# A change to a kernel

A Trainium2 kernel in Tile. Each change is traced through the code before it is run; then its result is given, and at the end why.

## The inputs

From the reference program:

~~~python
kernel_name = 'mk_xattn_ffn_d4_seqx_r8_631e70'
~~~

The reference program's inputs, by name, type and shape:

~~~text
x: float32 [64, 64, 128]
ctx_1024: float32 [64, 64, 128]
mask_Bx1xSxS2_ff0: float32 [64, 1, 64, 64]
L0_xattn_wq: float32 [128, 128]
L0_xattn_bq: float32 [128]
L0_xattn_wk: float32 [128, 128]
L0_xattn_bk: float32 [128]
L0_xattn_wv: float32 [128, 128]
L0_xattn_bv: float32 [128]
L0_xattn_wo: float32 [128, 128]
L0_xattn_bo: float32 [128]
L0_xattn_time_decay: float32 []
L0_ffn_router_w: float32 [8, 128]
L0_ffn_w1: float32 [8, 128, 512]
L0_ffn_w2: float32 [8, 512, 128]
L1_ffn_gate_w: float32 [8, 128]
L1_ffn_gate_b: float32 [8]
L1_ffn_W1: float32 [8, 128, 512]
L1_ffn_b1: float32 [8, 512]
L1_ffn_W2: float32 [8, 512, 128]
L1_ffn_b2: float32 [8, 128]
L2_xattn_wq: float32 [128, 16, 8]
L2_xattn_wk: float32 [128, 16, 8]
L2_xattn_wv: float32 [128, 16, 8]
L2_xattn_wo: float32 [16, 8, 128]
L2_ffn_weight: float32 [128, 128]
L2_ffn_bias: float32 [128]
L3_xattn_W_qa: float32 [8, 128, 128]
L3_xattn_b_qa: float32 [8, 128]
L3_xattn_W_ka: float32 [8, 128, 128]
L3_xattn_b_ka: float32 [8, 128]
L3_xattn_W_va: float32 [8, 128, 128]
L3_xattn_b_va: float32 [8, 128]
L3_xattn_W_qt: float32 [8, 128, 128]
L3_xattn_b_qt: float32 [8, 128]
L3_xattn_W_kt: float32 [8, 128, 128]
L3_xattn_b_kt: float32 [8, 128]
L3_xattn_W_vt: float32 [8, 128, 128]
L3_xattn_b_vt: float32 [8, 128]
L3_xattn_W_o: float32 [8, 128, 128]
L3_xattn_b_o: float32 [8, 128]
L3_xattn_W_ffn: float32 [8, 128, 128]
L3_xattn_b_ffn: float32 [8, 128]
L3_xattn_gamma: float32 [8, 128]
L3_xattn_beta: float32 [8, 128]
L3_xattn_gating_factor: float32 [8]
L3_ffn_scale: float32 [128]
L3_ffn_centroids: float32 [8, 128]
L3_ffn_up_w: float32 [8, 128, 512]
L3_ffn_down_w: float32 [8, 256, 128]
~~~

## The kernel

This version passes the check below. Parts that the changes do not touch are left out, as marked.

~~~python
from contextlib import ExitStack, nullcontext
import numpy as np
import concourse.bass as bass
import concourse.tile as tile
from concourse import mybir
from concourse._compat import with_exitstack
F32 = mybir.dt.float32
F16 = mybir.dt.float16
BF16 = mybir.dt.bfloat16
I32 = mybir.dt.int32
U32 = mybir.dt.uint32
AF = mybir.ActivationFunctionType
ALU = mybir.AluOpType
AX = mybir.AxisListType
PSUM = bass.MemoryType.PSUM
B, S, D = 64, 64, 128
NTOK = B * S
NT = NTOK // 128
NQ = NT // 4
P0 = 32768.0
P1 = 16.0
NEG = -998244352.0
VW = 18
class K:
    pass
class Pool:
    def __init__(self, p):
        self.p = p
        self.n = 0
    def __call__(self, shape, dt, tag, **kw):
        self.n += 1
        return self.p.tile(list(shape), dt, tag=tag, name=f"{tag}_{self.n}", **kw)
def bc(ap, axis, n):
    a = ap.unsqueeze(axis)
    shape = list(a.shape)
    shape[axis] = n
    return a.broadcast_to(tuple(shape))
def layer_norm(k, q, eps=1e-5, src=None, pool=None, tag="H", bufs=None):
    nc = k.nc
    st = k.sm([128, 4, 6], F32, "ln_st", bufs=4)
    for i in range(4):
        nc.vector.bn_stats(st[:, i, :], k.X[:, 4 * q + i, :] if src is None else src[:, i, :])
    w = k.sm([128, 7, 4], F32, "ln_w", bufs=4)
    nc.vector.tensor_tensor(w[:, 0], st[:, :, 1], st[:, :, 4], ALU.add)
    nc.vector.tensor_tensor(w[:, 1], st[:, :, 1], st[:, :, 4], ALU.subtract)
    nc.vector.tensor_tensor(w[:, 2], st[:, :, 2], st[:, :, 5], ALU.add)
    nc.vector.scalar_tensor_tensor(w[:, 3], w[:, 1], 0.25, w[:, 1], ALU.mult, ALU.mult)
    nc.vector.tensor_scalar(w[:, 2], w[:, 2], 1.0 / 128.0, eps, ALU.mult, ALU.add)
    nc.vector.tensor_tensor(w[:, 4], w[:, 2], w[:, 3], ALU.add)
    with k.tc.high_priority():
        nc.gpsimd.tensor_tensor(w[:, 5], w[:, 4], k.nhalf.broadcast_to((128, 4)), ALU.pow)
    nc.vector.scalar_tensor_tensor(w[:, 6], w[:, 0], -0.5, w[:, 5], ALU.mult, ALU.mult)
    H = (pool or k.hp)([128, 4, 128], F32, tag, bufs=bufs)
    for i in range(4):
        nc.scalar.activation(H[:, i, :], k.X[:, 4 * q + i, :] if src is None else src[:, i, :], AF.Identity,
                             bias=w[:, 6, i : i + 1], scale=w[:, 5, i : i + 1])
    return H
def transpose_quad(k, H, tag="HT", late=False):
    nc = k.nc
    ps = k.fy([128, 512], F32, "fy") if late else k.ps([128, 512], F32, "ps")
    for i in range(4):
        nc.tensor.transpose(ps[:, 128 * i : 128 * i + 128], H[:, i, :], k.id32)
    HT = k.wk([128, 512], F32, tag)
    nc.scalar.copy(HT, ps)
    return HT
def split16(k, E, src, scale, is_q):
    nc = k.nc
    v = src.rearrange("p t (h d) -> p (t h) d", h=16)
    e = E.rearrange("p t (h w d) -> p (t h) w d", h=16, w=3)
    hi = e[:, :, 0:2, :] if is_q else e[:, :, 0:3:2, :]
    lo = e[:, :, 2, :] if is_q else e[:, :, 1, :]
    nc.scalar.activation(hi, bc(v, 2, 2), AF.Copy, scale=scale)
    nc.vector.scalar_tensor_tensor(lo, v, scale, e[:, :, 0, :], ALU.mult, ALU.subtract)
def expand16(k, E, tag, bufs):
    nc = k.nc
    ps = k.ps([128, 4, 2, 128], F16, "ps")
    for t in range(2):
        for j in range(4):
            nc.tensor.transpose(ps[:96, j, t, :], E[:, t, 96 * j : 96 * j + 96], k.id16)
    ET = k.wk([128, 4, 2, 128], F16, tag, bufs=bufs)
    nc.scalar.copy(ET[:96], ps[:96])
    return ET
def values(k, grp, i):
    return k.VE[grp][i][:, : 4 * 8 * VW].rearrange("p (b h w) -> p b h w", b=4, h=8)
def value_block(k, grp, i, b, h):
    o = (b * 8 + h) * VW
    return k.VE[grp][i][:, o : o + 32]
def keys16(k, a, d):
    nc, L, q, grp = k.nc, a.L, a.q, a.grp
    u = 2 * q + d
    VE = values(k, grp, d)
    KE = k.wk([128, 2, 384], F16, "KE")
    if L == 1:
        C = k.wk([128, 2, 128], F32, "ctx")
        nc.sync.dma_start(C, k.d["ctx"][256 * u : 256 * u + 256].rearrange("(t p) d -> p t d", p=128))
        CV = k.wk([128, 4, 64], F32, "ctxv")
        nc.sync.dma_start(CV, k.d["ctxV"][:, 4 * u : 4 * u + 4, :])
        split16(k, KE, C, 1.0, False)
    else:
# ... lines 100 to 102 left out
        CT = a.CT[:, 256 * d : 256 * d + 256]
        W = k.W[L]
        kv = k.ps([128, 512], F32, "ps")
# ... lines 106 to 128 left out
    KT = expand16(k, KE, "KT", 2)
    KB = k.KB[grp][d]
# ... lines 131 to 133 left out
def query16(k, a, d):
    nc, L, q = k.nc, a.L, a.q
    if d == 0:
        a.H = layer_norm(k, q)
        if L != 1:
            a.HT = transpose_quad(k, a.H)
    QE = k.wk([128, 2, 384], F16, "QE")
    if L == 1:
        split16(k, QE, a.H[:, 2 * d : 2 * d + 2], 8.0 ** -0.5, True)
    else:
        W = k.W[L]
        qp = k.ps([128, 2, 128], F32, "ps")
        bias = k.bias.get("q%d" % L)
        if bias is not None:
            nc.tensor.matmul(qp.rearrange("p t e -> p (t e)"), lhsT=k.ones3, rhs=bc(bias, 1, 2), start=True, stop=False)
        for t in range(2):
            nc.tensor.matmul(qp[:, t], lhsT=a.HT[:, 256 * d + 128 * t : 256 * d + 128 * t + 128], rhs=W["q"],
                             start=(bias is None), stop=(bias is None or t == 1))
        split16(k, QE, qp, 8.0 ** -0.5, True)
    if L == 2:
        a.BP[d] = mask_parts(k, q, d)
    a.QT[d] = expand16(k, QE, "QT", 3)
def scores16(k, a, d):
    nc, L, QT, BP = k.nc, a.L, a.QT[d], a.BP[d]
    KB = k.KB[a.grp][d]
    mp = k.sm([128, 2, 16, 2], F16, "mp")
    mx = k.sm([128, 2, 16], F32, "mx")
    for t in range(2):
        if L == 1:
            z = k.wk([128, 16, 64], BF16, "z%d" % t)
            a.zs[d].append(z)
        for c in range(2):
            s1 = k.S([128, 512], F32, "S")
            for j in range(2):
                for b in range(2):
                    nc.tensor.matmul(s1[64 * b : 64 * b + 64, 256 * j : 256 * j + 256],
                                     lhsT=QT[:96, 2 * c + j, t, 64 * b : 64 * b + 64], rhs=KB[:96, 2 * c + j, 2 * t + b, :],
                                     start=(j == 0), stop=(L == 1 and j == 1))
            if L == 0:
                nc.tensor.matmul(s1, lhsT=k.istk2, rhs=bc(k.decay, 1, 8), start=False, stop=True)
            elif L == 2:
                for b in range(2):
                    nc.tensor.matmul(s1[64 * b : 64 * b + 64], lhsT=k.istk2[:, :64], rhs=bc(BP[:, 0, 2 * t + b, :], 1, 8),
                                     start=False, stop=True)
            sv = s1.rearrange("p (h c) -> p h c", h=8)
            if L == 1:
                zc = z[:, 8 * c : 8 * c + 8, :]
                nc.vector.scalar_tensor_tensor(zc, sv, 0.0, bc(k.ncausal, 1, 8), ALU.is_equal, ALU.max)
                nc.tensor.matmul(s1, lhsT=k.negid, rhs=zc.rearrange("p h c -> p (h c)"), start=False, stop=True, skip_group_check=True)
            nc.vector.tensor_reduce(mx[:, t, 8 * c : 8 * c + 8], sv, AX.X, ALU.max)
    w = k.sm([128, 2, 16], F32, "mw")
    nc.vector.tensor_scalar(mp[:, :, :, 0], mx, -1.0 / P0, None, ALU.mult)
    nc.vector.scalar_tensor_tensor(w, mp[:, :, :, 0], P0, mx, ALU.mult, ALU.add)
    nc.vector.tensor_scalar(mp[:, :, :, 1], w, -1.0 / P1, None, ALU.mult)
    mps = k.ps([32, 2, 128], F16, "ps")
    for t in range(2):
        nc.tensor.transpose(mps[:, t, :], mp[:, t].rearrange("p h w -> p (h w)"), k.id16)
    mT = k.sm([32, 2, 128], F16, "mT")
    nc.scalar.copy(mT, mps)
    for j in range(4):
        nc.sync.dma_start(QT[96:104, j], mT[8 * j : 8 * j + 8])
def finish16(k, a, d):
    nc, L, QT, BP = k.nc, a.L, a.QT[d], a.BP[d]
    KB = k.KB[a.grp][d]
    av = k.av([128, 2, 2, 2, 64], F32, "av")
    for t in range(2):
        for i in range(2):
# ... lines 201 to 215 left out
            PT = k.wk([128, 8, 64], F32, "PT", bufs=4)
            nc.scalar.activation(PT, sv, AF.Exp)
            for n, (p, b) in enumerate(hb):
                pp = p % 4
                nc.tensor.matmul(av[32 * pp : 32 * pp + 32, p // 4, t, b, :], lhsT=value_block(k, a.grp, d, 2 * t + b, p),
                                 rhs=PT[:, n, :], start=True, stop=True)
    T1 = k.wk([128, 2, 8, 32], F32, "T1")
    nc.vector.transpose(T1.rearrange("p i c w -> p (i c w)"), av.rearrange("p i t b c -> p (i t b c)"))
    rc = k.sm([128, 2, 8, 2], F32, "rc")
    nc.vector.reciprocal(rc, T1[:, :, :, 16:18])
    T2 = k.wk([128, 8, 2, 2, 8], F32, "T2")
    nc.vector.tensor_tensor(T2.rearrange("p c i h d -> p i c h d"), T1[:, :, :, 0:16].rearrange("p i c (h d) -> p i c h d", h=2),
                            bc(rc, 4, 8), ALU.mult)
    AT = k.wk([128, 2, 128], F32, "AT")
    nc.vector.transpose(AT.rearrange("p t n -> p (t n)"), T2.rearrange("p c i h d -> p (c i h d)"))
    attn_out(k, L, a.q, d, AT)
def attn_out(k, L, q, d, AT):
    nc = k.nc
    w = k.permid if L == 1 else k.W[L]["o"]
    b = k.bias.get("o%d" % L)
    op = k.av([128, 2, 128], F32, "av")
    if b is not None:
        nc.tensor.matmul(op.rearrange("p t e -> p (t e)"), lhsT=k.ones3, rhs=bc(b, 1, 2), start=True, stop=False)
    for t in range(2):
        nc.tensor.matmul(op[:, t], lhsT=AT[:, t, :], rhs=w, start=(b is None), stop=(b is None or t == 1))
    x = k.X[:, 4 * q + 2 * d : 4 * q + 2 * d + 2, :]
    nc.vector.tensor_tensor(x, x, op, ALU.add)
def mask_parts(k, q, d):
    nc = k.nc
    u = 2 * q + d
    M = k.l2([128, 2, 4, 64], F32, "mask")
    for h in range(2):
        nc.sync.dma_start(M[64 * h : 64 * h + 64], k.d["mask"][:, u])
    BP = k.wk([128, 2, 4, 64], F16, "BP", bufs=3)
    nc.gpsimd.tensor_scalar(M, M, -2.0e9, 2.0e9, ALU.max, ALU.min)
    nc.gpsimd.tensor_scalar(BP, M, 1.0 / P0, None, ALU.mult)
    W = k.l2([128, 2, 4, 64], F32, "maskw")
    nc.vector.scalar_tensor_tensor(W[64:], BP[64:], -P0, M[64:], ALU.mult, ALU.add)
    nc.scalar.activation(BP[64:], W[64:], AF.Copy, scale=1.0 / P1)
    return BP
def quantise(k, pool, x, n, ties):
    nc = k.nc
    xb = x.rearrange("p (b c) -> p b c", c=32)
    am = k.sm([128, n], F32, "qam")
    nc.vector.tensor_reduce(am, xb, AX.X, ALU.max, apply_absolute_value=True)
    sc = k.sm([128, n], F32, "qsc")
    nc.vector.tensor_scalar(sc, am, 1.0 / 7.5, 1e-30, ALU.mult, ALU.max)
    y = pool([128, n, 32], F32, "qy")
    rs = k.sm([128, n], F32, "qrs")
    nc.vector.reciprocal(rs, sc)
    nc.vector.tensor_tensor(y, xb, bc(rs, 2, 32), ALU.mult)
    e = pool([128, n, 32], F32, "qe")
    nc.vector.tensor_scalar(e.bitcast(I32), y.bitcast(I32), 0x7F800000, None, ALU.bitwise_and)
    c = pool([128, n, 32], F32, "qc")
    nc.vector.tensor_scalar(c, e, 1.0, 1.5 * 2.0 ** 20, ALU.max, ALU.mult)
    r = pool([128, n, 32], F32, "qr")
    nc.vector.tensor_tensor(r, y, c, ALU.add)
    nc.vector.tensor_tensor(r, r, c, ALU.subtract)
# ... lines 274 to 281 left out
def setup_quant(k):
    nc = k.nc
    w = k.tp([128, 128], F32, "wq2f")
    nc.sync.dma_start(w, k.d["wquant"])
    y = quantise(k, k.tp, w, 4, True)
    ps = k.ps([128, 128], F32, "ps")
    nc.tensor.transpose(ps, y.rearrange("p b c -> p (b c)"), k.id32)
    k.WQ = k.cp([128, 128], F32, "wqT")
    nc.vector.tensor_copy(k.WQ, ps)
def quant_linear(k, q):
    nc = k.nc
    H = layer_norm(k, q, pool=k.l2, tag="Hq")
    for d in range(2):
        y = quantise(k, k.l2, H[:, 2 * d : 2 * d + 2].rearrange("p t d -> p (t d)"), 8, False)
        yv = y.rearrange("p (t b) c -> p t (b c)", b=4)
        ps = k.fy([128, 256], F32, "fy")
        for t in range(2):
            nc.tensor.transpose(ps[:, 128 * t : 128 * t + 128], yv[:, t], k.id32)
        HT = k.l2([128, 256], F32, "HTq")
# ... lines 301 to 307 left out
def rope_split(k, E, s, ps, scale, is_q):
    nc = k.nc
    r = k.wk([128, 2, 128], F32, "z0")
    u = k.wk([128, 2, 64, 2], F32, "z1")
    pv = ps.rearrange("p t (c w) -> p t c w", w=2)
    sn = k.sin.rearrange("p (c w) -> p c w", w=2)
    nc.vector.tensor_tensor(r, ps, bc(k.cos, 1, 2), ALU.mult)
    nc.vector.tensor_tensor(u[:, :, :, 0], pv[:, :, :, 1], bc(sn[:, :, 0], 1, 2), ALU.mult)
    nc.vector.tensor_tensor(u[:, :, :, 1], pv[:, :, :, 0], bc(sn[:, :, 1], 1, 2), ALU.mult)
    nc.gpsimd.tensor_tensor(r, r, u.rearrange("p t c w -> p t (c w)"), ALU.add)
    e = E.rearrange("p t (h s w d) -> p (t h) s w d", h=8, s=2, w=3)[:, :, s]
    rv = r.rearrange("p t (h d) -> p (t h) d", h=8)
    hi = e[:, :, 0:2, :] if is_q else e[:, :, 0:3:2, :]
    lo = e[:, :, 2, :] if is_q else e[:, :, 1, :]
    nc.scalar.activation(hi, bc(rv, 2, 2), AF.Copy, scale=scale)
    nc.vector.scalar_tensor_tensor(lo, rv, scale, e[:, :, 0, :], ALU.mult, ALU.subtract)
def expand3(k, E, tag, bufs):
    nc = k.nc
    ET = k.wk([128, 8, 2, 128], F16, tag, bufs=bufs)
    for t in range(2):
        ps = k.ps([128, 8, 128], F16, "ps")
        for j in range(8):
            nc.tensor.transpose(ps[:96, j, :], E[:, t, 96 * j : 96 * j + 96], k.id16)
        nc.scalar.copy(ET[:96, :, t, :], ps[:96])
    return ET
def linear3(k, T, n, names, bias, late=False):
    nc = k.nc
    ps = k.fy([128, n, 128], F32, "fy") if late else k.ps([128, n, 128], F32, "ps")
    nc.tensor.matmul(ps.rearrange("p t e -> p (t e)"), lhsT=k.ones3, rhs=bc(k.bias[bias], 1, n), start=True, stop=False)
    for t in range(n):
        nc.tensor.matmul(ps[:, t], lhsT=T[:, 128 * t : 128 * t + 128], rhs=k.ffn3 if names == "ffn" else k.W[3][names], start=False, stop=(t == n - 1))
    return ps
def blocks3(k, grp, d):
    return k.KB[grp][d].rearrange("p j b c -> p (j b c)").rearrange("p (j b c) -> p j b c", j=8, b=4)
def keys3(k, a, d):
    nc, q, grp = k.nc, a.q, a.grp
    if d == 0:
        a.CT = k.wk([128, 512], F32, "ctx")
        nc.sync.dma_start(a.CT, k.d["ctxT"][:, 512 * q : 512 * q + 512])
    CT = a.CT[:, 256 * d : 256 * d + 256]
    vp = k.ps([128, 4, 128], F32, "ps")
# ... lines 349 to 354 left out
    KE = k.wk([128, 2, 768], F16, "KE")
    for s in range(2):
        rope_split(k, KE, s, linear3(k, CT, 2, ("ka", "kt")[s], ("ka", "kt")[s]), 1.0, False)
    KT = expand3(k, KE, "KT", 2)
    KB = blocks3(k, grp, d)
    for s in range(2):
        nc.sync.dma_start(KB[48 * s : 48 * s + 48, :, :, 64 * s : 64 * s + 64].rearrange("p j b c -> p (j b) c"),
                          KT[48 * s : 48 * s + 48].rearrange("p j t (b c) -> p (j t b) c", b=2))
def query3(k, a, d):
    nc, q = k.nc, a.q
    if d == 0:
        a.Y = layer_norm(k, q, tag="Y")
        a.HT = transpose_quad(k, a.Y)
    QE = k.wk([128, 2, 768], F16, "QE")
    for s in range(2):
        rope_split(k, QE, s, linear3(k, a.HT[:, 256 * d : 256 * d + 256], 2, ("qa", "qt")[s], ("qa", "qt")[s]),
                   0.25 if s == 0 else k.ratio, True)
    a.QT[d] = expand3(k, QE, "QT", 3)
def scores3(k, a, d):
    nc, QT = k.nc, a.QT[d]
    KB = blocks3(k, a.grp, d)
    mp = k.sm([128, 2, 2, 8], F16, "mp")
    mx = k.sm([128, 2, 8], F32, "mx")
    for t in range(2):
        for c in range(2):
            s1 = k.S([128, 512], F32, "S")
            for j in range(4):
                for b in range(2):
                    nc.tensor.matmul(s1[64 * b : 64 * b + 64, 128 * j : 128 * j + 128], lhsT=QT[:96, 4 * c + j, t, 64 * b : 64 * b + 64],
                                     rhs=KB[:96, 4 * c + j, 2 * t + b, :], start=(j == 0), stop=(j == 3))
            nc.vector.tensor_reduce(mx[:, t, 4 * c : 4 * c + 4], s1.rearrange("p (h c) -> p h c", h=4), AX.X, ALU.max)
    w = k.sm([128, 2, 8], F32, "mw")
    nc.vector.tensor_scalar(mp[:, :, 0], mx, -1.0 / P0, None, ALU.mult)
    nc.vector.scalar_tensor_tensor(w, mp[:, :, 0], P0, mx, ALU.mult, ALU.add)
    nc.vector.tensor_scalar(mp[:, :, 1], w, -1.0 / P1, None, ALU.mult)
    mps = k.ps([16, 2, 128], F16, "ps")
    for t in range(2):
        nc.tensor.transpose(mps[:, t, :], mp[:, t].rearrange("p w j -> p (w j)"), k.id16)
    mT = k.sm([16, 2, 128], F16, "mT")
    nc.scalar.copy(mT, mps)
    for w in range(2):
        nc.sync.dma_start(QT[96 + w : 97 + w], mT[8 * w : 8 * w + 8])
def finish3(k, a, d):
    nc, QT = k.nc, a.QT[d]
    KB = blocks3(k, a.grp, d)
    av = k.av([128, 2, 2, 2, 64], F32, "av")
    for t in range(2):
        for b in range(2):
            s = k.S([128, 512], F32, "S")
            sv = s.rearrange("p (h c) -> p h c", h=8)
            for j in range(8):
                nc.tensor.matmul(sv[:, j, :], lhsT=KB[:98, j, 2 * t + b, :], rhs=QT[:98, j, t, 64 * b : 64 * b + 64],
                                 start=(j == 0), stop=(j == 7))
            PT = k.wk([128, 8, 64], F32, "PT", bufs=4)
            nc.scalar.activation(PT, sv, AF.Exp)
            for j in range(8):
                pp = j % 4
                nc.tensor.matmul(av[32 * pp : 32 * pp + 32, j // 4, t, b, :], lhsT=value_block(k, a.grp, d, 2 * t + b, j),
                                 rhs=PT[:, j, :], start=True, stop=True)
    T1 = k.wk([128, 2, 8, 32], F32, "T1")
    nc.vector.transpose(T1.rearrange("p i c w -> p (i c w)"), av.rearrange("p i t b c -> p (i t b c)"))
    rc = k.sm([128, 2, 8], F32, "rc")
    nc.vector.reciprocal(rc, T1[:, :, :, 16])
    T2 = k.wk([128, 8, 2, 16], F32, "T2")
    nc.vector.tensor_tensor(T2.rearrange("p c i d -> p i c d"), T1[:, :, :, 0:16], bc(rc, 3, 16), ALU.mult)
    AT = k.wk([128, 2, 128], F32, "AT")
    nc.vector.transpose(AT.rearrange("p t n -> p (t n)"), T2.rearrange("p c i d -> p (c i d)"))
    op = k.av([128, 2, 128], F32, "av")
    nc.tensor.matmul(op.rearrange("p t e -> p (t e)"), lhsT=k.ones3, rhs=bc(k.bias["o3"], 1, 2), start=True, stop=False)
    for t in range(2):
        nc.tensor.matmul(op[:, t], lhsT=AT[:, t, :], rhs=k.W[3]["o"], start=False, stop=(t == 1))
    y = a.Y[:, 2 * d : 2 * d + 2, :]
    nc.vector.tensor_tensor(y, y, op, ALU.add)
def last3(k, a):
    nc, q = k.nc, a.q
    Z = layer_norm(k, q, src=a.Y)
    ZT = transpose_quad(k, Z, "RT", True)
    fp = linear3(k, ZT, 4, "ffn", "ffn3", True)
    x = k.X[:, 4 * q : 4 * q + 4, :]
    nc.vector.scalar_tensor_tensor(x, fp, 0.0, x, ALU.max, ALU.add)
def init3(k, grp, duos=range(2)):
    nc = k.nc
    for i in duos:
        KB, VE = k.KB[grp][i], values(k, grp, i)
        nc.gpsimd.memset(KB, 0.0)
        nc.gpsimd.memset(k.VE[grp][i], 0.0)
        nc.gpsimd.memset(VE[:, :, :, 16:17], 1.0)
        nc.sync.dma_start(KB[96:98].rearrange("p j b c -> p (j b c)"), k.d["mrow3"])
def load_weights(k, L):
    parts = {0: [("watt", 0, "qkvo")], 2: [("watt", 512, "qkvo")], 3: [("w3", 0, ["ka", "kt", "va", "vt"]), ("w3", 512, ["qa", "qt", "o"])]}[L]
    k.W[L] = {}
    for src, o, names in parts:
        w = k.wl([128, 512], F32, "w")
        n = 128 * len(names)
        k.nc.sync.dma_start(w[:, :n], k.d[src][:, o : o + n])
        k.W[L].update({x: w[:, 128 * i : 128 * i + 128] for i, x in enumerate(names)})
# ... lines 451 to 464 left out
    ps = k.ps([3, 128], F32, "ps")
    nc.tensor.matmul(ps, lhsT=g[:, 2:5], rhs=k.ffn3, start=True, stop=True)
# ... lines 467 to 469 left out
class Moe:
    def __init__(self, layer, k2, ncol, cap, nchunk):
        self.layer, self.k2, self.ncol, self.cap, self.nchunk = layer, k2, ncol, cap, nchunk
    def tiles(self, quads):
        return 4 * self.k2 * quads + 7
MOE = {0: Moe(0, 2, 8, 1281.0, 4), 1: Moe(1, 2, 16, 320.0, 4), 3: Moe(3, 1, 8, None, 2)}
def route_quad(k, m, q, R, RT, grp):
    nc, L, n, kk = k.nc, m.layer, m.ncol, m.k2
# ... lines 478 to 487 left out
    ix = k.sm([128, 4, 8], U32, "ix")
# ... lines 489 to 493 left out
    M = k.gp([128, kk, 4, 8], F32, "M%d" % kk)
# ... lines 495 to 513 left out
    W = k.sm([128, kk, 4, 8], F32, "mr")
# ... lines 515 to 561 left out
    for t in range(4):
        for c in range(2):
            ix = bass.IndirectOffsetOnAxis(ap=pos[:, c, t : t + 1].bitcast(U32), axis=0)
            k.xb1.wrote(nc.gpsimd.indirect_dma_start(k.xb1.ap, ix, R[:, t, :], None, bounds_check=5119, oob_is_err=False), L)
    return gpos, wts
def need(k, i, others, reason=mybir.DependencyReason.DATA):
    for o in others:
        k.tc.add_manual_dep(i, o.name, mybir.DependencyInfo(mybir.DependencyClass.Sync, reason), reason="rows by index")
class Rows:
    def __init__(self, k, ap, name):
        self.k, self.ap, self.name = k, ap, name
        self.stage, self.writers, self.readers, self.old = None, [], [], []
    def wrote(self, i, stage):
        k, i = self.k, i.ins
        if stage != self.stage:
            self.old, self.stage, self.writers, self.readers = self.readers + self.writers, stage, [], []
        key = f"{self.name}{stage}"
        k.tc.declare_no_dep(i, group=key, reason="rows of their own")
        k.tc.add_to_no_dep_group(key, i)
        need(k, i, self.old, mybir.DependencyReason.ANTI)
        self.writers.append(i)
    def read(self, i):
        need(self.k, i.ins, self.writers)
        self.readers.append(i.ins)
def expert_tiles(k, m, grp, parts, places):
    nc, L, kk, NTL = k.nc, m.layer, m.k2, m.tiles(len(parts))
    cn = k.base[L]
    if k.first[L] is not None:
        cn = k.sm([128, 8], F32, "cn")
        nc.vector.tensor_tensor(cn, k.base[L], k.first[L], ALU.subtract)
    n = 4 * len(parts)
    w17 = k.sm([128, 8, n], F32, "w17", bufs=1)
    nc.vector.tensor_tensor(w17, bc(cn, 2, n), bc(k.iota128[:, :n], 1, 8), ALU.is_gt)
    nt = k.sm([128, 8], F32, "nt")
    nc.vector.tensor_reduce(nt, w17, AX.X, ALU.add)
    w8 = k.sm([128, 8, 8], F32, "w8")
    nc.vector.tensor_tensor(w8, k.lower8.rearrange("p (a b) -> p a b", a=8), bc(nt, 1, 8), ALU.mult)
    ce = k.sm([128, 8], F32, "ce")
    nc.vector.tensor_reduce(ce, w8, AX.X, ALU.add)
    yo = k.sm([128, 8], F32, "yo")
    nc.vector.tensor_tensor(yo, ce, nt, ALU.subtract)
    nc.vector.tensor_scalar(yo, yo, 128.0, None, ALU.mult)
    Dm = k.sm([1, NTL, 8], F32, "Dm", bufs=1)
    nc.vector.tensor_tensor(Dm, bc(k.iotat[0:1, :NTL], 2, 8), bc(ce[0:1], 1, NTL), ALU.is_ge)
    tb = k.sm([1, NTL], F32, "tb")
    nc.vector.tensor_reduce(tb, Dm, AX.X, ALU.add)
    ti = k.rp([1, NTL], I32, "ti")
    nc.vector.tensor_scalar(ti, tb, 7.0, None, ALU.min)
    for M, pf, wts, R in parts:
        W = k.sm([128, kk, 4, 8], F32, "mr")
        nc.vector.tensor_tensor(W, M, bc(bc(yo, 1, 4), 1, kk), ALU.mult)
        yf = k.sm([128, kk, 4], F32, "yf")
        nc.vector.tensor_reduce(yf, W, AX.X, ALU.add)
        pos = k.gp([128, kk, 4], I32, "pos")
        nc.vector.tensor_tensor(pos, yf, pf, ALU.add)
        for t in range(4):
            for c in range(kk):
                ix = bass.IndirectOffsetOnAxis(ap=pos[:, c, t : t + 1].bitcast(U32), axis=0)
                k.xb[grp].wrote(nc.gpsimd.indirect_dma_start(k.xb[grp].ap[: 128 * NTL], ix, R[:, t, :], None), L)
            yield
        places.append((pos, wts))
    return ti
PAUSE = 12
def after(k, done, n):
    return k.tc.issue_after(done[-n]) if len(done) >= n else nullcontext()
def experts(k, m, grp, parts, places):
    nc, L, nch, ntl = k.nc, m.layer, m.nchunk, m.tiles(len(parts))
    ti = yield from expert_tiles(k, m, grp, parts, places)
    pairs = [range(i, min(i + 2, ntl)) for i in range(0, ntl, 2)]
    X, W, H, Y, XT = {}, {}, {}, {}, {}
    def load(g):
        X[g] = k.fx([128, 2, 128], F32, "xt")
        n = len(pairs[g])
        k.xb[grp].read(nc.sync.dma_start(X[g][:, :n], k.xb[grp].ap[256 * g : 256 * g + 128 * n].rearrange("(t p) d -> p t d", p=128)))
        for n, i in enumerate(pairs[g]):
            with after(k, k.sp_ins, 12):
                e = nc.sync.value_load(ti[0:1, i : i + 1], min_val=0, max_val=7)
            W[i] = k.fw([128, 512 + 128 * nch], F32, "wt")
            k.sp_ins.append(nc.sync.dma_start(W[i], k.d["w_ffn%d" % L][bass.ds(e * 128, 128), :]).ins)
    def turn(g):
        n = len(pairs[g])
        ps = k.ps([128, n, 128], F32, "ps")
        for t in range(n):
            nc.tensor.transpose(ps[:, t], X[g][:, t], k.id32)
        XT[g] = k.fx([128, 2, 128], F32, "xT")
        nc.scalar.copy(XT[g][:, :n], ps)
    def up(g, n):
        i = pairs[g][n]
        u = k.S([128, 4, 128], F32, "S")
        for c in range(4):
            nc.tensor.matmul(u[:, c], lhsT=W[i][:, 128 * c : 128 * c + 128], rhs=XT[g][:, n], start=True, stop=True)
        h = H[i] = k.fx([128, nch, 128], F32, "h")
        gate = u[:, 4 - nch : 4]
        nc.scalar.activation(h, gate, AF.Tanh, scale=0.5)
        nc.vector.scalar_tensor_tensor(h, h, 1.0, gate, ALU.add, ALU.mult)
        if L == 3:
            nc.vector.tensor_tensor(h, h, u[:, 0:2], ALU.mult)
    def down(g, n):
        i = pairs[g][n]
        if n == 0:
            Y[g] = k.fy([128, len(pairs[g]), 128], F32, "fy")
        for c in range(nch):
            nc.tensor.matmul(Y[g][:, n], lhsT=H[i][:, c], rhs=W[i][:, 512 + 128 * c : 640 + 128 * c],
                             start=(c == 0), stop=(c == nch - 1))
        if i == pairs[g][-1]:
            ys = k.fx([128, 2, 128], F32, "ys")
            m_ = len(pairs[g])
            nc.scalar.copy(ys[:, :m_], Y[g])
            nc.sync.dma_start(k.yb[grp][256 * g : 256 * g + 128 * m_].rearrange("(t p) d -> p t d", p=128), ys[:, :m_])
    load(0)
    for _ in range(PAUSE):
        yield
    turn(0)
    last = None
    for g, pr in enumerate(pairs):
        if g + 1 < len(pairs):
            load(g + 1)
        for n in range(len(pr)):
            up(g, n)
            if last is not None:
                down(*last)
            last = (g, n)
            if n == 1 or len(pr) == 1:
                if g + 1 < len(pairs):
                    turn(g + 1)
            yield
    down(*last)
    yield
def experts1(k):
    nc = k.nc
    for e in range(8):
        xt = k.f1([128, 5, 128], F32, "xt1")
        k.xb1.read(nc.sync.dma_start(xt, k.xb1.ap[640 * e : 640 * e + 640].rearrange("(t p) d -> p t d", p=128)))
        wu = k.f1([128, 516], F32, "wu1")
        nc.sync.dma_start(wu, k.d["up1"][128 * e : 128 * e + 128])
        wd = k.f1([128, 512], F32, "wd1")
        nc.sync.dma_start(wd, k.d["down1"][:, 512 * e : 512 * e + 512])
        b2 = k.f1([128, 128], F32, "b21")
        nc.sync.dma_start(b2, k.d["b2"][e])
        for s0, n in ((0, 2), (2, 2), (4, 1)):
            xp = k.ps([128, 128 * n], F32, "ps")
            for t in range(n):
                nc.tensor.transpose(xp[:, 128 * t : 128 * t + 128], xt[:, s0 + t, :], k.id32)
            h = k.f1([128, 4, 128 * n], F32, "h1")
            xT = k.f1([128, 128 * n], F32, "xT1")
            nc.scalar.copy(xT, xp)
            for c in range(4):
                up = k.S([128, 128 * n], F32, "S")
                nc.tensor.matmul(up, lhsT=wu[:, 128 * c : 128 * c + 128], rhs=xT, start=True, stop=True)
                b = wu[:, 512 + c : 513 + c]
                if c % 2 == 0:
                    nc.scalar.activation(h[:, c], up, AF.Relu, bias=b)
                else:
                    nc.vector.tensor_scalar(h[:, c], up, b, 0.0, ALU.add, ALU.max)
            yp = k.ps([128, n, 128], F32, "ps")
            for t in range(n):
                for c in range(4):
                    nc.tensor.matmul(yp[:, t], lhsT=h[:, c, 128 * t : 128 * t + 128], rhs=wd[:, 128 * c : 128 * c + 128],
                                     start=(c == 0), stop=(c == 3))
            ys = k.f1([128, n, 128], F32, "ys1")
            nc.vector.tensor_tensor(ys, yp, bc(b2, 1, n), ALU.add)
            r = 640 * e + 128 * s0
            nc.sync.dma_start(k.yb1[r : r + 128 * n].rearrange("(t p) d -> p t d", p=128), ys)
def combine1(k, q, gpos, wts):
    nc = k.nc
    for t in range(4):
        x = k.X[:, 4 * q + t, :]
        for c in range(2):
            y = k.yg([128, 128], F32, "yg")
            nc.gpsimd.indirect_dma_start(y, None, k.yb1, bass.IndirectOffsetOnAxis(ap=gpos[:, c, t : t + 1].bitcast(U32), axis=0))
            nc.vector.scalar_tensor_tensor(x, y, wts[:, c, t : t + 1], x, ALU.mult, ALU.add)
def combine_quad(k, q, pos, wts, kk, grp, ntl):
    nc = k.nc
    for t in range(4):
        x = k.X[:, 4 * q + t, :]
        for c in range(kk):
            y = k.yg([128, 128], F32, "yg")
            nc.gpsimd.indirect_dma_start(y, None, k.yb[grp][: 128 * ntl],
                                         bass.IndirectOffsetOnAxis(ap=pos[:, c, t : t + 1].bitcast(U32), axis=0))
            nc.vector.scalar_tensor_tensor(x, y, 0.5 if wts is None else wts[:, c, t : t + 1], x, ALU.mult, ALU.add)
def moe_route(k, L, q, grp):
    nc, m = k.nc, MOE[L]
    x = k.X[:, 4 * q : 4 * q + 4, :]
    H = layer_norm(k, q, tag="R", bufs=4)
    if L != 1:
        nc.gpsimd.tensor_tensor(x, x, H, ALU.add)
    if L == 3:
        H = rms_norm(k, H)
    HT = transpose_quad(k, H, "RT", True)
    r = route_quad(k, m, q, H, HT, grp)
    return r if L == 1 else r + (H,)
def rms_norm(k, H):
    nc = k.nc
    ss = k.sm([128, 4], F32, "ss")
    sq = k.sm([128, 128], F32, "sq", bufs=1)
    for t in range(4):
        nc.scalar.activation(sq, H[:, t], AF.Square, accum_out=ss[:, t : t + 1])
    nc.vector.tensor_scalar(ss, ss, 1.0 / 128.0, 1e-6, ALU.mult, ALU.add)
    rs = k.sm([128, 4], F32, "rs")
    with k.tc.high_priority():
        nc.gpsimd.tensor_tensor(rs, ss, k.nhalf.broadcast_to((128, 4)), ALU.pow)
    R = H
    for t in range(4):
        nc.vector.scalar_tensor_tensor(R[:, t], k.rscale, rs[:, t : t + 1], H[:, t], ALU.mult, ALU.mult)
    return R
def setup_moe(k):
# ... lines 768 to 771 left out
    nc.sync.dma_start(rw, d["routers"])
    for i, L in enumerate((0, 1, 3)):
        k.router[L] = rw[:, 8 * i : 8 * i + 8]
    k.rscale = cp([128, 128], F32, "rscale")
# ... lines 776 to 778 left out
    dp = k.dram
    k.xb = [Rows(k, dp([39 * 128, 128], F32, f"xb{g}"), f"xb{g}") for g in range(2)]
    k.xb1 = Rows(k, dp([5120, 128], F32, "xb1"), "xb1")
    k.yb1 = dp([5120, 128], F32, "yb1")
    k.yb = [dp([39 * 128, 128], F32, f"yb{g}") for g in range(2)]
def clear_rows(k):
    for g in range(2):
        k.xb[g].wrote(k.nc.sync.dma_start(k.xb[g].ap.rearrange("(t p) d -> p t d", p=128), bc(k.zero, 1, 39)), None)
    k.xb1.wrote(k.nc.sync.dma_start(k.xb1.ap.rearrange("(t p) d -> p t d", p=128), bc(k.zero, 1, 40)), None)
class Att:
    def __init__(self, k, L, q):
        self.k, self.L, self.q, self.grp = k, L, q, q % 2
        self.QT, self.BP, self.zs = [None, None], [None, None], [[], []]
    def keys(self, d):
        (keys3 if self.L == 3 else keys16)(self.k, self, d)
    def query(self, d):
        (query3 if self.L == 3 else query16)(self.k, self, d)
    def scores(self, d):
        (scores3 if self.L == 3 else scores16)(self.k, self, d)
    def finish(self, d):
        (finish3 if self.L == 3 else finish16)(self.k, self, d)
        if self.L == 3 and d == 1:
            last3(self.k, self)
AHEAD = [("keys", 3), ("query", 2), ("scores", 1)]
def pipeline(items, before_keys, before, post, between, barrier=None, cross=None, ready=lambda a: True):
    units = [(a, d) for a in items for d in range(2)]
    n = len(units)
    done = {"keys": 0, "query": 0, "scores": 0, "before": 0}
    lim = n if barrier is None else 2 * barrier
    def upto(what, i):
        i = min(i + 1, n if what == "keys" else lim)
        while done[what] < i:
            a, d = units[done[what]]
            done[what] += 1
            if what == "before":
                if d == 0:
                    before(a)
                continue
            if what == "keys":
                before_keys(a, d)
            getattr(a, what)(d)
    for i, (a, d) in enumerate(units):
        upto("keys", i)
        upto("before", i)
        while done["before"] < min(i + 6, lim) and ready(units[done["before"]][0]):
            upto("before", done["before"])
        upto("query", i)
        upto("scores", i)
        between()
        for what, ahead in AHEAD:
            if what == "query":
                upto("before", i + ahead)
            upto(what, i + ahead)
        between()
        a.finish(d)
        if d == 1:
            post(a)
        between()
        if i + 1 == lim and lim < n:
            cross()
            lim = n
class scope:
    def __init__(self, k, **pools):
        self.k, self.pools, self.st = k, pools, ExitStack()
    def __enter__(self):
        for n, bufs in self.pools.items():
            setattr(self.k, n, Pool(self.st.enter_context(self.k.tc.tile_pool(name=n, bufs=bufs))))
    def __exit__(self, *a):
        return self.st.__exit__(*a)
def expert_scope(k, L):
    return scope(k, f1=2) if L == 1 else scope(k, fx=2, fw=4)
def moe_stage(k, L, groups):
    m = MOE[L]
    if L == 1:
        pw = {q: moe_route(k, L, q, grp) for grp, quads in enumerate(groups) for q in quads}
        with expert_scope(k, 1):
            experts1(k)
        for q in pw:
            combine1(k, q, *pw[q])
        return
    st = ExitStack()
    st.enter_context(expert_scope(k, L))
    for grp, quads in enumerate(groups):
        k.first[L] = k.base[L]
        n = m.tiles(len(quads))
        places = []
        for _ in experts(k, m, grp, [moe_route(k, L, q, grp) for q in quads], places):
            pass
        for q, (pos, wts) in zip(quads, places):
            combine_quad(k, q, pos, wts, m.k2, grp, n)
    st.close()
CST = {}
# ... lines 871 to 896 left out
def head_rows():
    r = np.arange(128)
    pp, i, h2, d = r // 32, (r // 16) % 2, (r // 8) % 2, r % 8
    return (2 * (4 * i + pp) + h2) * 8 + d
def v_cols():
    r = np.arange(128)
    return (2 * ((r // 8) % 8) + r // 64) * 8 + r % 8
def head_rows3():
    r = np.arange(128)
    return (4 * ((r // 16) % 2) + r // 32) * 16 + r % 16
def rope_table():
    inv = (1.0 / 10000.0 ** (np.arange(0, 16, 2, dtype=np.float32) / np.float32(16))).astype(np.float32)
    fr = np.arange(64, dtype=np.float32)[:, None] * inv[None, :]
    emb = np.concatenate([fr, fr], 1)
    sgn = np.where(np.arange(16) % 2 == 0, -1.0, 1.0).astype(np.float32)
    cs = np.concatenate([np.tile(np.cos(emb), (1, 8)), np.tile(np.sin(emb) * sgn, (1, 8))], 1)
    return np.tile(cs, (2, 1)).astype(np.float32)
BIAS = ["q0", "k0", "o0", "f2", "qa", "qt", "ka", "kt", "o3", "ffn3"]
BIAS_N = 128 * len(BIAS) + 16
def layout(a):
    f = {}
    ctx = a["ctx_1024"].reshape(NTOK, D)
# ... lines 919 to 961 left out
def load_x(k, q):
    k.nc.sync.dma_start(k.X[:, 4 * q : 4 * q + 4, :], k.d["x"][512 * q : 512 * q + 512].rearrange("(t p) d -> p t d", p=128))
# ... lines 964 to 977 left out
    nc, d, cp, tp = k.nc, k.d, k.cp, k.tp
    cst = cp([128, d["cst"].shape[1]], F32, "cst")
    nc.sync.dma_start(cst, d["cst"])
    k.X = cp([128, NT, 128], F32, "X")
    load_x(k, 0)
    k.W = {}
# ... lines 984 to 993 left out
    def c(n):
        return (cstt if CST[n][2] else cst)[:, CST[n][0] : CST[n][1]]
    k.id32, k.permid, k.ncausal, k.m3 = c("id"), c("permid"), c("ncausal"), c("m3")
    for n in ("iota8", "row1", "iota128", "lower8", "iotat"):
        setattr(k, n, c(n))
    k.nhalf = cp([128, 1], F32, "nhalf")
# ... lines 1000 to 1039 left out
    ps = k.ps([3, 8], F32, "ps")
    nc.tensor.matmul(ps, lhsT=mh, rhs=cen, start=True, stop=True)
# ... lines 1042 to 1045 left out
def init16(k, grp):
    nc = k.nc
    for i in range(2):
        KB, VE = k.KB[grp][i], values(k, grp, i)
        nc.gpsimd.memset(KB, 0.0)
        nc.gpsimd.memset(k.VE[grp][i], 0.0)
        nc.gpsimd.memset(VE[:64, :, :, 16:17], 1.0)
        nc.gpsimd.memset(VE[64:, :, :, 17:18], 1.0)
        nc.sync.dma_start(KB[96:104].rearrange("p j b c -> p j (b c)"), k.d["mrow"])
class Work:
    def __init__(self):
        self.gens, self.n = [], 0
    def step(self, n):
        while n > 0 and self.gens:
            try:
                next(self.gens[0])
                n -= 1
            except StopIteration:
                self.gens.pop(0)
    def finish(self):
        self.step(1 << 30)
    def add(self, g):
        self.n += 1
        self.gens.append(g)
    def done(self, g):
        return self.n - len(self.gens) > g
    def upto(self, g):
        while not self.done(g):
            self.step(1)
def whole(k, groups, later):
    m0, m3 = MOE[0], MOE[3]
    A, Bq = groups
    route, st = {}, {}
    work = Work()
    scopes = {}
    gof = {q: g for g, qs in enumerate(groups) for q in qs}
    def before(a):
        q = a.q
        if a.L == 1:
            work.upto(gof[q])
            if q == Bq[0]:
                scopes[0].__exit__(None, None, None)
            combine_quad(k, q, *st[0, gof[q]][q - groups[gof[q]][0]], 2, gof[q], m0.tiles(len(groups[gof[q]])))
        elif a.L == 2:
            combine1(k, q, *route[1, q])
    def post(a):
        q, L = a.q, a.L
        if L == 2:
            quant_linear(k, q)
            if q == NQ - 1:
                scopes[2].__exit__(None, None, None)
            return
        g = gof[q]
        if L != 1 and q == groups[g][0]:
            k.first[L] = k.base[L]
        route[L, q] = moe_route(k, L, q, g)
        if L != 1 and q == groups[g][-1]:
            if g == 0:
                work.finish()
                scopes[L] = expert_scope(k, L)
                scopes[L].__enter__()
            st[L, g] = []
            work.add(experts(k, MOE[L], g, [route[L, i] for i in groups[g]], st[L, g]))
    def between():
        work.step(4)
    def before_keys(a, d):
        if (a.L, a.q, d) == (0, 1, 1):
            later()
        if a.L == 3 and a.q == 0 and d == 0:
            load_weights(k, 3)
        if a.L == 3 and a.q < 2:
            init3(k, a.grp, [d])
    def ready(a):
        return a.L != 1 or work.done(gof[a.q])
    def cross():
        with expert_scope(k, 1):
            experts1(k)
        scopes[2] = scope(k, l2=2)
        scopes[2].__enter__()
    items = [Att(k, L, q) for L in range(4) for q in range(NQ)]
    pipeline(items, before_keys, before, post, between, 2 * NQ, cross, ready)
    for g, qs in enumerate(groups):
        work.upto(2 + g)
        for q in qs:
            combine_quad(k, q, *st[3, g][q - qs[0]], 1, g, m3.tiles(len(qs)))
    scopes[3].__exit__(None, None, None)
@with_exitstack
def kernel_body(ctx, tc, d, out, stages="all", quads=range(NQ), groups=((0, 1, 2, 3), (4, 5, 6, 7))):
    nc = tc.nc
    k = K()
    k.nc, k.tc, k.d = nc, tc, d
    k.sp_ins = []
    def pool(name, bufs, **kw):
        return Pool(ctx.enter_context(tc.tile_pool(name=name, bufs=bufs, **kw)))
    k.cp = pool("cp", 1)
    k.wl = pool("wl", 3)
    k.wk = pool("wk", 2)
    k.sm = pool("sm", 2)
    k.rp = pool("rp", 2)
    k.gp = pool("gp", 9)
    k.hp = pool("hp", 2)
    k.yg = pool("yg", 4)
    k.S = pool("S", 3, space=PSUM)
    k.ps = pool("ps", 3, space=PSUM)
    k.av = pool("av", 1, space=PSUM)
    k.fy = pool("fy", 1, space=PSUM)
    k.dram = pool("dram", 1, space=bass.MemoryType.DRAM)
    tp = scope(k, tp=1)
    tp.__enter__()
    setup(k)
    def later():
        setup_later(k)
        tp.__exit__(None, None, None)
    if stages != "all":
        later()
    for g in range(2):
        if stages != "all" and 6 in stages:
            if g == 0:
                load_weights(k, 3)
            init3(k, g)
        else:
            init16(k, g)
    if stages == "all":
        whole(k, groups, later)
    else:
        for s in stages:
            if s in (1, 3, 7):
                moe_stage(k, {1: 0, 3: 1, 7: 3}[s], groups)
                continue
            if s == 5:
                with scope(k, l2=2):
                    for q in quads:
                        quant_linear(k, q)
            else:
                nop = lambda *a: None
                with scope(k, l2=2):
                    pipeline([Att(k, s // 2, q) for q in quads], nop, nop, nop, nop)
    for q in quads:
        nc.sync.dma_start(out[512 * q : 512 * q + 512].rearrange("(t p) d -> p t d", p=128), k.X[:, 4 * q : 4 * q + 4, :])
_OUT = ((NTOK, D), "float32")
def kernel(**inputs):
    import concourse.bacc as bacc
    from concourse.bass_utils import run_bass_kernel_spmd
    a = {n: np.asarray(v) for n, v in inputs.items()}
    arrays = layout(a)
    nc = bacc.Bacc("TRN2", target_bir_lowering=False, num_devices=1)
    aps = {n: nc.dram_tensor("in_" + n, v.shape, mybir.dt.from_np(v.dtype), kind="ExternalInput").ap() for n, v in arrays.items()}
    out = nc.dram_tensor("out", _OUT[0], F32, kind="ExternalOutput").ap()
    with tile.TileContext(nc) as tc:
        kernel_body(tc, aps, out)
    r = run_bass_kernel_spmd(nc, [{"in_" + n: v for n, v in arrays.items()}], core_ids=[0])
    return r.results[0]["out"].reshape(B, S, D)
~~~

## The check

Each version is built for the chip and then run in the instruction-level simulator with its race detector on. The run must end, and the outputs must be finite and agree with the reference within bounds. A version can fail by a data race, a semaphore race, a deadlock, NaN or inf, wrong values, a read of memory that it has not written, or a refusal by the build. The simulator fills memory that was never written with NaN and refuses most reads of bytes that still belong to an earlier tile. Tile gives a tile its slot at its first write; tiles of one tag take their slots in the order in which the code first writes them, while other ready work may be reordered; a deadlock over slots is found when the kernel is built.

## Change 1, to the kernel above

~~~diff
--- before.py
+++ after.py
@@ -47,8 +47,7 @@
     nc.vector.scalar_tensor_tensor(w[:, 3], w[:, 1], 0.25, w[:, 1], ALU.mult, ALU.mult)
     nc.vector.tensor_scalar(w[:, 2], w[:, 2], 1.0 / 128.0, eps, ALU.mult, ALU.add)
     nc.vector.tensor_tensor(w[:, 4], w[:, 2], w[:, 3], ALU.add)
-    with k.tc.high_priority():
-        nc.gpsimd.tensor_tensor(w[:, 5], w[:, 4], k.nhalf.broadcast_to((128, 4)), ALU.pow)
+    k.pow = nc.gpsimd.tensor_tensor(w[:, 5], w[:, 4], k.nhalf.broadcast_to((128, 4)), ALU.pow).ins
     nc.vector.scalar_tensor_tensor(w[:, 6], w[:, 0], -0.5, w[:, 5], ALU.mult, ALU.mult)
     H = (pool or k.hp)([128, 4, 128], F32, tag, bufs=bufs)
     for i in range(4):
@@ -152,7 +151,7 @@
         split16(k, QE, qp, 8.0 ** -0.5, True)
     if L == 2:
         a.BP[d] = mask_parts(k, q, d)
-    a.QT[d] = expand16(k, QE, "QT", 3)
+    a.QT[d] = expand16(k, QE, "QT", 4)
 def scores16(k, a, d):
     nc, L, QT, BP = k.nc, a.L, a.QT[d], a.BP[d]
     KB = k.KB[a.grp][d]
@@ -237,7 +236,7 @@
     if b is not None:
         nc.tensor.matmul(op.rearrange("p t e -> p (t e)"), lhsT=k.ones3, rhs=bc(b, 1, 2), start=True, stop=False)
     for t in range(2):
-        nc.tensor.matmul(op[:, t], lhsT=AT[:, t, :], rhs=w, start=(b is None), stop=(b is None or t == 1))
+        k.mark = nc.tensor.matmul(op[:, t], lhsT=AT[:, t, :], rhs=w, start=(b is None), stop=(b is None or t == 1)).ins
     x = k.X[:, 4 * q + 2 * d : 4 * q + 2 * d + 2, :]
     nc.vector.tensor_tensor(x, x, op, ALU.add)
 def mask_parts(k, q, d):
@@ -246,7 +245,7 @@
     M = k.l2([128, 2, 4, 64], F32, "mask")
     for h in range(2):
         nc.sync.dma_start(M[64 * h : 64 * h + 64], k.d["mask"][:, u])
-    BP = k.wk([128, 2, 4, 64], F16, "BP", bufs=3)
+    BP = k.l2([128, 2, 4, 64], F16, "BP", bufs=4)
     nc.gpsimd.tensor_scalar(M, M, -2.0e9, 2.0e9, ALU.max, ALU.min)
     nc.gpsimd.tensor_scalar(BP, M, 1.0 / P0, None, ALU.mult)
     W = k.l2([128, 2, 4, 64], F32, "maskw")
@@ -363,13 +362,13 @@
 def query3(k, a, d):
     nc, q = k.nc, a.q
     if d == 0:
-        a.Y = layer_norm(k, q, tag="Y")
+        a.Y = layer_norm(k, q)
         a.HT = transpose_quad(k, a.Y)
     QE = k.wk([128, 2, 768], F16, "QE")
     for s in range(2):
         rope_split(k, QE, s, linear3(k, a.HT[:, 256 * d : 256 * d + 256], 2, ("qa", "qt")[s], ("qa", "qt")[s]),
                    0.25 if s == 0 else k.ratio, True)
-    a.QT[d] = expand3(k, QE, "QT", 3)
+    a.QT[d] = expand3(k, QE, "QT", 4)
 def scores3(k, a, d):
     nc, QT = k.nc, a.QT[d]
     KB = blocks3(k, a.grp, d)
@@ -422,7 +421,7 @@
     op = k.av([128, 2, 128], F32, "av")
     nc.tensor.matmul(op.rearrange("p t e -> p (t e)"), lhsT=k.ones3, rhs=bc(k.bias["o3"], 1, 2), start=True, stop=False)
     for t in range(2):
-        nc.tensor.matmul(op[:, t], lhsT=AT[:, t, :], rhs=k.W[3]["o"], start=False, stop=(t == 1))
+        k.mark = nc.tensor.matmul(op[:, t], lhsT=AT[:, t, :], rhs=k.W[3]["o"], start=False, stop=(t == 1)).ins
     y = a.Y[:, 2 * d : 2 * d + 2, :]
     nc.vector.tensor_tensor(y, y, op, ALU.add)
 def last3(k, a):
@@ -584,7 +583,7 @@
         need(self.k, i.ins, self.writers)
         self.readers.append(i.ins)
 def expert_tiles(k, m, grp, parts, places):
-    nc, L, kk, NTL = k.nc, m.layer, m.k2, m.tiles(len(parts))
+    nc, L, kk, NTL, xb = k.nc, m.layer, m.k2, m.tiles(len(parts)), k.xb[grp % 2]
     cn = k.base[L]
     if k.first[L] is not None:
         cn = k.sm([128, 8], F32, "cn")
@@ -617,7 +616,8 @@
         for t in range(4):
             for c in range(kk):
                 ix = bass.IndirectOffsetOnAxis(ap=pos[:, c, t : t + 1].bitcast(U32), axis=0)
-                k.xb[grp].wrote(nc.gpsimd.indirect_dma_start(k.xb[grp].ap[: 128 * NTL], ix, R[:, t, :], None), L)
+                with k.tc.issue_after(k.pow):
+                    xb.wrote(nc.gpsimd.indirect_dma_start(xb.ap[: 128 * NTL], ix, R[:, t, :], None), (L, grp))
             yield
         places.append((pos, wts))
     return ti
@@ -627,12 +627,13 @@
 def experts(k, m, grp, parts, places):
     nc, L, nch, ntl = k.nc, m.layer, m.nchunk, m.tiles(len(parts))
     ti = yield from expert_tiles(k, m, grp, parts, places)
+    xb, yb = k.xb[grp % 2], k.yb[grp % 2]
     pairs = [range(i, min(i + 2, ntl)) for i in range(0, ntl, 2)]
     X, W, H, Y, XT = {}, {}, {}, {}, {}
     def load(g):
         X[g] = k.fx([128, 2, 128], F32, "xt")
         n = len(pairs[g])
-        k.xb[grp].read(nc.sync.dma_start(X[g][:, :n], k.xb[grp].ap[256 * g : 256 * g + 128 * n].rearrange("(t p) d -> p t d", p=128)))
+        xb.read(nc.sync.dma_start(X[g][:, :n], xb.ap[256 * g : 256 * g + 128 * n].rearrange("(t p) d -> p t d", p=128)))
         for n, i in enumerate(pairs[g]):
             with after(k, k.sp_ins, 12):
                 e = nc.sync.value_load(ti[0:1, i : i + 1], min_val=0, max_val=7)
@@ -641,8 +642,9 @@
     def turn(g):
         n = len(pairs[g])
         ps = k.ps([128, n, 128], F32, "ps")
-        for t in range(n):
-            nc.tensor.transpose(ps[:, t], X[g][:, t], k.id32)
+        with k.tc.issue_after(k.mark):
+            for t in range(n):
+                nc.tensor.transpose(ps[:, t], X[g][:, t], k.id32)
         XT[g] = k.fx([128, 2, 128], F32, "xT")
         nc.scalar.copy(XT[g][:, :n], ps)
     def up(g, n):
@@ -667,7 +669,7 @@
             ys = k.fx([128, 2, 128], F32, "ys")
             m_ = len(pairs[g])
             nc.scalar.copy(ys[:, :m_], Y[g])
-            nc.sync.dma_start(k.yb[grp][256 * g : 256 * g + 128 * m_].rearrange("(t p) d -> p t d", p=128), ys[:, :m_])
+            nc.sync.dma_start(yb[256 * g : 256 * g + 128 * m_].rearrange("(t p) d -> p t d", p=128), ys[:, :m_])
     load(0)
     for _ in range(PAUSE):
         yield
@@ -736,7 +738,7 @@
         x = k.X[:, 4 * q + t, :]
         for c in range(kk):
             y = k.yg([128, 128], F32, "yg")
-            nc.gpsimd.indirect_dma_start(y, None, k.yb[grp][: 128 * ntl],
+            nc.gpsimd.indirect_dma_start(y, None, k.yb[grp % 2][: 128 * ntl],
                                          bass.IndirectOffsetOnAxis(ap=pos[:, c, t : t + 1].bitcast(U32), axis=0))
             nc.vector.scalar_tensor_tensor(x, y, 0.5 if wts is None else wts[:, c, t : t + 1], x, ALU.mult, ALU.add)
 def moe_route(k, L, q, grp):
@@ -758,7 +760,7 @@
         nc.scalar.activation(sq, H[:, t], AF.Square, accum_out=ss[:, t : t + 1])
     nc.vector.tensor_scalar(ss, ss, 1.0 / 128.0, 1e-6, ALU.mult, ALU.add)
     rs = k.sm([128, 4], F32, "rs")
-    with k.tc.high_priority():
+    if True:
         nc.gpsimd.tensor_tensor(rs, ss, k.nhalf.broadcast_to((128, 4)), ALU.pow)
     R = H
     for t in range(4):
@@ -799,7 +801,7 @@
         (finish3 if self.L == 3 else finish16)(self.k, self, d)
         if self.L == 3 and d == 1:
             last3(self.k, self)
-AHEAD = [("keys", 3), ("query", 2), ("scores", 1)]
+AHEAD = [[("keys", 3), ("query", 3), ("scores", 1)]] * 3 + [[("keys", 3), ("query", 2), ("scores", 1)]]
 def pipeline(items, before_keys, before, post, between, barrier=None, cross=None, ready=lambda a: True):
     units = [(a, d) for a in items for d in range(2)]
     n = len(units)
@@ -825,7 +827,7 @@
         upto("query", i)
         upto("scores", i)
         between()
-        for what, ahead in AHEAD:
+        for what, ahead in AHEAD[a.L]:
             if what == "query":
                 upto("before", i + ahead)
             upto(what, i + ahead)
@@ -1073,19 +1075,22 @@
         while not self.done(g):
             self.step(1)
 def whole(k, groups, later):
-    m0, m3 = MOE[0], MOE[3]
-    A, Bq = groups
     route, st = {}, {}
     work = Work()
     scopes = {}
-    gof = {q: g for g, qs in enumerate(groups) for q in qs}
+    gof = {L: {q: g for g, qs in enumerate(groups[L]) for q in qs} for L in groups}
+    late = [(L, g) for L in (0, 3) for g in range(len(groups[L]))]
+    def combine(L, q):
+        g = gof[L][q]
+        qs = groups[L][g]
+        combine_quad(k, q, *st[L, g][q - qs[0]], MOE[L].k2, g, MOE[L].tiles(len(qs)))
     def before(a):
         q = a.q
         if a.L == 1:
-            work.upto(gof[q])
-            if q == Bq[0]:
+            work.upto(gof[0][q])
+            if q == groups[0][-1][0]:
                 scopes[0].__exit__(None, None, None)
-            combine_quad(k, q, *st[0, gof[q]][q - groups[gof[q]][0]], 2, gof[q], m0.tiles(len(groups[gof[q]])))
+            combine(0, q)
         elif a.L == 2:
             combine1(k, q, *route[1, q])
     def post(a):
@@ -1095,17 +1100,17 @@
             if q == NQ - 1:
                 scopes[2].__exit__(None, None, None)
             return
-        g = gof[q]
-        if L != 1 and q == groups[g][0]:
+        g = 0 if L == 1 else gof[L][q]
+        if L != 1 and q == groups[L][g][0]:
             k.first[L] = k.base[L]
         route[L, q] = moe_route(k, L, q, g)
-        if L != 1 and q == groups[g][-1]:
+        if L != 1 and q == groups[L][g][-1]:
             if g == 0:
                 work.finish()
                 scopes[L] = expert_scope(k, L)
                 scopes[L].__enter__()
             st[L, g] = []
-            work.add(experts(k, MOE[L], g, [route[L, i] for i in groups[g]], st[L, g]))
+            work.add(experts(k, MOE[L], g, [route[L, i] for i in groups[L][g]], st[L, g]))
     def between():
         work.step(4)
     def before_keys(a, d):
@@ -1116,7 +1121,7 @@
         if a.L == 3 and a.q < 2:
             init3(k, a.grp, [d])
     def ready(a):
-        return a.L != 1 or work.done(gof[a.q])
+        return a.L != 1 or work.done(gof[0][a.q])
     def cross():
         with expert_scope(k, 1):
             experts1(k)
@@ -1124,13 +1129,14 @@
         scopes[2].__enter__()
     items = [Att(k, L, q) for L in range(4) for q in range(NQ)]
     pipeline(items, before_keys, before, post, between, 2 * NQ, cross, ready)
-    for g, qs in enumerate(groups):
-        work.upto(2 + g)
+    for g, qs in enumerate(groups[3]):
+        work.upto(late.index((3, g)))
         for q in qs:
-            combine_quad(k, q, *st[3, g][q - qs[0]], 1, g, m3.tiles(len(qs)))
+            combine(3, q)
     scopes[3].__exit__(None, None, None)
+GROUPS = {0: ((0, 1, 2, 3), (4, 5, 6, 7)), 3: ((0, 1, 2, 3), (4, 5, 6), (7,))}
 @with_exitstack
-def kernel_body(ctx, tc, d, out, stages="all", quads=range(NQ), groups=((0, 1, 2, 3), (4, 5, 6, 7))):
+def kernel_body(ctx, tc, d, out, stages="all", quads=range(NQ), groups=GROUPS):
     nc = tc.nc
     k = K()
     k.nc, k.tc, k.d = nc, tc, d
@@ -1139,11 +1145,11 @@
         return Pool(ctx.enter_context(tc.tile_pool(name=name, bufs=bufs, **kw)))
     k.cp = pool("cp", 1)
     k.wl = pool("wl", 3)
-    k.wk = pool("wk", 2)
+    k.wk = pool("wk", 3)
     k.sm = pool("sm", 2)
     k.rp = pool("rp", 2)
     k.gp = pool("gp", 9)
-    k.hp = pool("hp", 2)
+    k.hp = pool("hp", 3)
     k.yg = pool("yg", 4)
     k.S = pool("S", 3, space=PSUM)
     k.ps = pool("ps", 3, space=PSUM)
@@ -1170,7 +1176,8 @@
     else:
         for s in stages:
             if s in (1, 3, 7):
-                moe_stage(k, {1: 0, 3: 1, 7: 3}[s], groups)
+                L = {1: 0, 3: 1, 7: 3}[s]
+                moe_stage(k, L, groups[0 if L == 1 else L])
                 continue
             if s == 5:
                 with scope(k, l2=2):
~~~

### Trace

1. The diff, in order.
- `layer_norm`: the pow loses `high_priority` and is kept as `k.pow`.
- `query16`, `query3`: QT bufs go 3 to 4. `query3` takes tag "H" instead of "Y".
- `attn_out`, `finish3`: the last matmul is kept as `k.mark`.
- `mask_parts`: BP moves from wk (3 slots) to l2 (4 slots).
- `expert_tiles`, `experts`, `combine_quad`: buffers are indexed `grp % 2`; the write stage becomes `(L, grp)`; the scatters issue after `k.pow`.
- `turn`: transposes issue after `k.mark`.
- `rms_norm`: no priority.
- `AHEAD`: per layer, query 3 ahead for layers 0 to 2.
- `whole`, `moe_stage`, `GROUPS`: groups per layer, with layer 3 split 4, 3, 1.
- Pools: wk 2 to 3, hp 2 to 3.

2. Is `k.pow` set before a scatter, and `k.mark` before `turn`? `experts` is added in `post`, after `moe_route` has run `layer_norm` and after `a.finish(d)`. Both names exist. `k.pow` is on GpSimd, as the scatters are; `k.mark` is on TensorE, as the transposes are. Each edge points back to an instruction already traced. A cycle would need the marked matmul to depend on a later transpose, and nothing printed gives that.

3. Group 2 of layer 3 reuses `xb[0]` and `yb[0]`. Does the stage key protect group 0's rows? `if stage != self.stage` moves readers and writers into `old`, and (3,2) differs from (3,0), so the new scatters need group 0's loads. With the old key `L` the stage would have stayed 3 and these explicit needs on group 0's loads would have been missing. The no-dependency group name carries the tuple too, so it is distinct. Group sizes: `4*1*4+7`=23, 19 and 11 tiles, all under 39.

4. Group 2 writes `yb[0]` while group 0's outputs are combined only at the end. Order of tracing: the final loop calls `work.upto(late.index((3, 0)))`, where late is (0,0),(0,1),(3,0),(3,1),(3,2), giving 2. `post` for q=7 adds group 2, and the following `between` steps `work.step(4)`. A generator of group 2 starts only after group 1 is exhausted. Group 1 is added at q=6, with 19 tiles and 10 pairs: 12 scatter yields, 12 pauses, 19 tile yields and one more, 44 in all. From q=6's post to the end there are the `between` after post, then three for each of the two units of q=7: 7 calls of 4, so 28 steps. Group 1 is therefore unfinished when the loop combines group 0, whose gathers are traced before any write of group 2. `upto(3)` and `upto(4)` follow with group 1 combined between them. Values survive.

5. Lifetimes under query 3 ahead. At unit i, QT is held for i and for i+1 to i+3, which is four tiles in four slots. BP follows the same count, with four slots in l2. l2 is opened by `cross` and the first layer-2 query is traced after it, because `lim` is 2*barrier until then. BP's last use is in layer 2's finish, before `scopes[2].__exit__` at q=7. Those sizes match the new distance.

6. Y under tag "H": `a.Y` for quad q is read until `last3`. With query 2 ahead in layer 3, the Y of q and q+1 are live. `last3` then asks for one more H for Z: three tiles in three slots. At unit (q,1), query i+2 is (q+1,1), so q+2 is not yet first written. This closes.

7. The pools now grow across many tags, so does SBUF still hold them? Per partition, wk tags without their own bufs, sized to the largest tile of the tag: KE 3072 (2*768 F16), QE 3072, ctx 2048, ctxv 1024, HT 2048, RT 2048, z0 2048 and z1 2048 (16*64 BF16), T1 2048, T2 1024, AT 1024. That is 21504 a slot, 43008 before and 64512 now. Fixed ones: KT 2*4096=8192, QT 4*4096=16384, PT 4*2048=8192. wk comes to 97280. The net change is +21504 for wk, +4096 for QT, -3072 for BP, and -2048 in hp (H gains 2048, Y gives up 4096): +20480 bytes in the base pools. This is large, so the total is worth forming.

8. The other residents. hp: H 3*2048 and R 4*2048, 14336. wl: 3*2048=6144. yg: 4*512=2048. X: 32*128*4=16384. KB: `blocks3` and its slices of 8 blocks, 4 columns groups and 128 wide name 4096 elements. F16 is implied by the HWDGE copy out of F16 KT, which cannot cast. That is 8192 for each of 2 groups by 2 duos, 32768. VE: the last block is 558+32=590 elements, F32 beside PT, 2360*4=9440. The allocation lines of KB and VE are left out; the sizes come from use.
Sum: 97280+14336+6144+2048+16384+32768+9440 = 178400.

9. The scope on top. In layers 0 and 3, `scope(k, fx=2, fw=4)`. For layer 0, fw is 4*1024*4=16384; fx is 2*(1024+1024+2048+1024)=10240. Together 26624. In `cross`, f1 is 2*(2560+2080+2048+512+4096+1024+1024)=26688. 178400+26624=205024.

10. The small pools. sm: ln_st 4*384=1536, ln_w 4*448=1792, mp, mx and mw 256 each, mT 1024, rc 256, sq 512, w17 512, w8 512, Dm for 39 tiles 1248, mr 512, tb 312, ix 256: 9240. gp at 9 slots: M2 256, M1 128, pos 32, so 3744. rscale and WQ in cp: 1024. Total 219032, before cst, bias, rope, identities, routers, some small printed tags and the tags on the omitted lines.
The Trainium skill's SBUF page gives 224 KiB active less 16 KiB of descriptor scratch on trn2, about 208 KiB or 212992 bytes. This part alone is 6040 bytes over. Without the 20480 the same sum is 198552, which leaves 14440 for the omitted constants, so the passing version is consistent with this count.

11. Correction to the scope choice: the overflow does not hang on one layer's scope. Layer 0's expert scope and f1 in `cross` are within 64 bytes of each other. Layer 2's l2, with mask, maskw, Hq, four quantiser tiles and HTq at two slots plus BP 4096, is 26624 too, so every phase after setup peaks alike.

12. Weighing: the ordering changes (stage key, `grp % 2`, QT and BP counts, late combine) close on printed lines. The third slot for every default wk tag does not fit in the partition. Space is allotted while the kernel is built, ahead of any simulation, so the forecast is a refusal for lack of SBUF. The uncertainty lies in the unseen allocations of KB and VE.

Verdict before the run: the build refuses it (chance of passing: 12 in 100).

### Result

The version was refused by the build.

~~~text
ValueError: Not enough space for pool "tp" with 23.0625 kb per partition, max_allocated=0 in MemoryType.SB. There was 6.4375 kb per partition left
  Pool allocated at kernel.py:847
  line 1202, in kernel: kernel_body(tc, aps, out)
~~~

## Trying a fix

Steps 7 and 12 found this fault. The message's pool "tp" needs 23.0625 kb where 6.4375 kb are left, 16.625 kb short. The change's `k.wk = pool("wk", 3)` alone adds step 7's 21504 bytes, or 21 kb, so returning that pool to two slots covers it.

~~~diff
--- before.py
+++ after.py
@@ -1146,5 +1146,5 @@
     k.cp = pool("cp", 1)
     k.wl = pool("wl", 3)
-    k.wk = pool("wk", 3)
+    k.wk = pool("wk", 2)
     k.sm = pool("sm", 2)
     k.rp = pool("rp", 2)
~~~

With two wk slots, 27.4375 kb should remain for "tp" and the later scopes. Step 9's f1 takes 26.06 kb and step 11's l2 takes 26 kb, so unseen l2 tiles above 1.4375 kb in all their slots together would fail. QT keeps four slots of its own. HT and QE are used up within a quad's queries, and z0 and z1 need two because scores stay one ahead, so the longer query lead should bring no slot deadlock. Chance of passing: 83 in 100.

The patched version passed the check.

The run confirms that the patched version builds and passes the whole check; it was not run on a chip. The patch cures the fault and gives up only the third slot of the default wk tags. The fourth QT slot, BP in l2 and the query lead stay. The passing run also clears the forecast's worry over unseen l2 tiles. Keeping three slots on a few chosen tags through their own `bufs` was not run.

## Why change 1 failed

The rule that decides comes from the message and the printed code: SBUF pools that are open together share the room of one partition, and the setup pool opened by `tp = scope(k, tp=1)` stands beside every base pool in SBUF. Before the change, two slots for each default wk tag left it room. A tag without its own `bufs` takes the pool's count, so one digit multiplied across all of them.

On a chip. The build refuses this version, so no program exists and nothing reaches a chip.

The trace in hindsight. Steps 7 and 12 decided it by naming the third wk slot. Step 10 is false in at least two terms: "ln_st 4*384=1536" is 4*96 = 384, and "ln_w 4*448=1792" is, before padding, 4*112 = 448. Before padding, the sm sum "9240" is therefore 6744, the total "219032" is 216536, "6040 bytes over" is 3544, "198552" is 196056 and "14440" is 16936. The overflow stands. The trace added up only the later scopes, while the build stopped earlier, at the setup pool. The KB and VE sizes rested on left-out allocations, inferred from use. Step 11's "every phase after setup peaks alike" is too wide: between `scopes[0].__exit__` in layer 1 and `cross` no temporary pool is open, and layer 3's expert scope, with `nchunk` 2, takes 12288 + 8192 = 20480 bytes. The refused build tested none of the orderings of steps 3 to 6. The patched version keeps those lines and passed, which agrees with them as a whole but tests no single one alone.

To carry over. When the default `bufs` of a pool with many tags rises, multiply the added slots by the sum of all its default tags, and compare the result with the room left beside each temporary pool, the setup pool included.
